# A change to a kernel

A Trainium2 kernel in raw Bass. Each change is traced through the code before it is run; then its result is given, and at the end why.

## The inputs

The reference program's inputs, by name, type and shape:

~~~text
x: float32 [16, 64, 256]
ctx_1024: float32 [16, 1601, 256]
L0_xattn_Wq: float32 [256, 256]
L0_xattn_bq: float32 [256]
L0_xattn_Wk: float32 [256, 256]
L0_xattn_bk: float32 [256]
L0_xattn_Wv: float32 [256, 256]
L0_xattn_bv: float32 [256]
L0_xattn_Wo: float32 [256, 256]
L0_xattn_bo: float32 [256]
L0_attn_weight_q: float32 [256, 256]
L0_attn_weight_k: float32 [256, 256]
L0_attn_weight_v: float32 [256, 256]
L0_attn_theta: float32 [256]
L0_ffn_in_proj_w: float32 [768, 256]
L0_ffn_in_proj_b: float32 [768]
L0_ffn_out_proj_w: float32 [256, 256]
L0_ffn_out_proj_b: float32 [256]
L0_ffn_ln1_g: float32 [256]
L0_ffn_ln1_b: float32 [256]
L0_ffn_ln2_g: float32 [256]
L0_ffn_ln2_b: float32 [256]
L0_ffn_wg: float32 [256, 8]
L0_ffn_w1: float32 [8, 256, 1024]
L0_ffn_b1: float32 [8, 1024]
L0_ffn_w2: float32 [8, 1024, 256]
L0_ffn_b2: float32 [8, 256]
L1_xattn_norm_w: float32 [256]
L1_xattn_norm_b: float32 [256]
L1_xattn_norm1_w: float32 [256]
L1_xattn_norm1_b: float32 [256]
L1_xattn_Wq: float32 [256, 256]
L1_xattn_bq: float32 [256]
L1_xattn_Wk: float32 [256, 256]
L1_xattn_bk: float32 [256]
L1_xattn_Wv: float32 [256, 256]
L1_xattn_bv: float32 [256]
L1_xattn_Wo: float32 [256, 256]
L1_xattn_bo: float32 [256]
L1_attn_input_weights: float32 [256, 256]
L1_attn_xis: float32 [256]
L1_attn_proj_matrix: float32 [256, 256]
L1_ffn_q_node_w: float32 [15, 256]
L1_ffn_q_node_b: float32 [15]
L1_ffn_q_w1: float32 [16, 256, 64]
L1_ffn_q_b1: float32 [16, 64]
L1_ffn_q_w2: float32 [16, 64, 256]
L1_ffn_q_b2: float32 [16, 256]
L1_ffn_k_node_w: float32 [15, 256]
L1_ffn_k_node_b: float32 [15]
L1_ffn_k_w1: float32 [16, 256, 64]
L1_ffn_k_b1: float32 [16, 64]
L1_ffn_k_w2: float32 [16, 64, 256]
L1_ffn_k_b2: float32 [16, 256]
L1_ffn_v_node_w: float32 [15, 256]
L1_ffn_v_node_b: float32 [15]
L1_ffn_v_w1: float32 [16, 256, 64]
L1_ffn_v_b1: float32 [16, 64]
L1_ffn_v_w2: float32 [16, 64, 256]
L1_ffn_v_b2: float32 [16, 256]
~~~

## The kernel

This version passes the check below. Parts that the changes do not touch are left out, as marked.

~~~python
from contextlib import ExitStack
import concourse.bass as bass
import numpy as np
from concourse import mybir
F32 = mybir.dt.float32
BF16 = mybir.dt.bfloat16
F32R = mybir.dt.float32r
ALU = mybir.AluOpType
ACT = mybir.ActivationFunctionType
X = mybir.AxisListType.X
XY = mybir.AxisListType.XY
B, L, D = 16, 64, 256
S = 1601
P = 128
N = B * L
NT = N // P
KD = D // P
NC = -(-S // P)
# ... lines 19 to 24 left out
EPS = 1e-5
# ... lines 26 to 29 left out
H1, HD1 = 16, 16
NLEAF, NNODE, DEPTH, TREES = 16, 15, 4, 3
HALF = N // 2
PACKS = {
# ... lines 34 to 37 left out
    "pb1": [("mha_wqT", 512), ("mha_wkT", 512), ("mha_wvT", 512), ("mha_bq", 2), ("mha_bk", 2),
           ("mha_bv", 256), ("mha_mask", 2 * P), ("mha_woT", 512), ("mha_bo", 256),
# ... lines 40 to 48 stand in the diff
}
WIDTH = {k: sum(n for _, n in v) for k, v in PACKS.items()}
# ... lines 51 to 62 left out
        self.nc, self.sig = nc, None
        self.psum = ctx.enter_context(nc.psum_tensor("psum", [P, 8, 512], F32))
        self.params, self.packs = {}, {}
    def tensor(self, ctx, name, shape, dt=F32):
        return ctx.enter_context(self.nc.sbuf_tensor(name, shape, dt))
    def phase(self, build, *args):
        self.sig = Signals(self.nc)
        build(self, *args)
        self.sig.close()
    def load_pack(self, ctx, pack):
        tile = self.tensor(ctx, pack, [P, WIDTH[pack]])
        self.packs[pack] = tile
        at = 0
        for name, n in PACKS[pack]:
            self.params[name] = tile[:, at:at + n]
            at += n
        return tile
    def p(self, name):
        return self.params[name]
    def w(self, name):
        return self.params[name].rearrange("p (k n) -> p k n", k=KD)
def natural(dram):
    return dram.rearrange("(t b) l d -> (b l) t d", t=NT)
def norm_vector(dve, sig, tag, scratch, src, dst, ready=(), gain=None, shift=None):
    stats, moments, var, std, rstd = scratch
# ... lines 88 to 109 left out
def norm_scalar(act, sig, tag, scratch):
    act.wait_ge(sig(f"{tag}_var"), 1)
    act.activation(scratch[3][:, :], scratch[2][:, :], ACT.Sqrt).then_inc(sig(f"{tag}_std"), 1)
def turn_tensor(pe, core, tag, src, first, ready, free=()):
    for s, v in free:
        pe.wait_ge(s, v)
    for c in range(2):
        for s, each in ready:
            pe.wait_ge(s, 4 * (c + 1) if each else 1)
        for k in range(KD):
            for j in range(4):
                last = pe.transpose(core.psum[:, first + 2 * c + k, j * P:(j + 1) * P],
                                    src[:, 4 * c + j, k * P:(k + 1) * P], core.p("ident"))
            last.then_inc(core.sig(f"{tag}_ps"), 1)
# ... lines 124 to 127 left out
def turn_scalar(act, core, tag, dst, first, group=False, affine=None):
    for c in range(2):
        act.wait_ge(core.sig(f"{tag}_ps"), 2 * c + 1)
        out, bank = dst[:, 0, c * HALF:(c + 1) * HALF], core.psum[:, first + 2 * c, :]
        if group:
            out, bank = by_group(dst, 0, c), grouped(bank)
        if affine:
            last = act.activation(out, bank, ACT.Identity, bias=affine[1][:, 0:1], scale=affine[0][:, 0:1])
        else:
            last = act.activation(out, bank, ACT.Copy)
        last.then_inc(core.sig(f"{tag}_a"), 1)
def turn_vector(dve, core, tag, dst, first, group=False, affine=None):
    for c in range(2):
        dve.wait_ge(core.sig(f"{tag}_ps"), 2 * c + 2)
        out, bank = dst[:, 1, c * HALF:(c + 1) * HALF], core.psum[:, first + 2 * c + 1, :]
        if group:
            out, bank = by_group(dst, 1, c), grouped(bank)
        if affine:
            last = dve.tensor_scalar(out, bank, affine[0][:, 1:2], affine[1][:, 1:2], ALU.mult, ALU.add)
        else:
            last = dve.tensor_copy(out, bank)
        last.then_inc(core.sig(f"{tag}_d"), 1)
def project_tensor(pe, core, tag, weight, src, first, src_tag, free=(), ready=()):
    for s, v in tuple(free) + tuple(ready):
        pe.wait_ge(s, v)
    for c in range(2):
        pe.wait_ge(core.sig(f"{src_tag}_a"), c + 1)
        pe.wait_ge(core.sig(f"{src_tag}_d"), c + 1)
        for m in range(KD):
            for k in range(KD):
                last = pe.matmul(core.psum[:, first + 2 * c + m, :], weight[:, k, m * P:(m + 1) * P],
                                 src[:, k, c * HALF:(c + 1) * HALF], start=(k == 0), stop=(k == KD - 1))
            last.then_inc(core.sig(f"{tag}_ps"), 1)
def project_scalar(act, core, tag, dst, first, bias=None, scale=1.0):
    for c in range(2):
        act.wait_ge(core.sig(f"{tag}_ps"), 2 * c + 1)
        b = 0.0 if bias is None else bias[:, 0:1]
        act.activation(dst[:, 0, c * HALF:(c + 1) * HALF], core.psum[:, first + 2 * c, :],
                       ACT.Identity, bias=b, scale=scale).then_inc(core.sig(f"{tag}_a"), 1)
def project_vector(dve, core, tag, dst, first, bias, op=ALU.add):
    for c in range(2):
        dve.wait_ge(core.sig(f"{tag}_ps"), 2 * c + 2)
        dve.tensor_scalar(dst[:, 1, c * HALF:(c + 1) * HALF], core.psum[:, first + 2 * c + 1, :],
                          bias[:, 1:2], None, op).then_inc(core.sig(f"{tag}_d"), 1)
def both(sig, tag, v=2):
    return [(sig(f"{tag}_a"), v), (sig(f"{tag}_d"), v)]
# ... lines 174 to 185 left out
def scratch_of(core, ctx, name):
    return (core.tensor(ctx, f"{name}_stats", [P, NT, 6]), core.tensor(ctx, f"{name}_moments", [P, NT, 2]),
            core.tensor(ctx, f"{name}_var", [P, NT]), core.tensor(ctx, f"{name}_std", [P, NT]),
            core.tensor(ctx, f"{name}_rstd", [P, NT]))
def phase_topk_read(core, x, drams, cstats):
    nc, sig, ps = core.nc, core.sig, core.psum
    with ExitStack() as ctx:
        ctx_rows, ctxT = drams["ctx_rows"], drams["ctxT"]
        params = core.load_pack(ctx, "pa")
        scratch = scratch_of(core, ctx, "a_ln")
# ... lines 196 to 215 left out
        T_BANK, V_BANK, SUM_BANK = 4, 6, 7
        SHARE = 4
        ones = core.tensor(ctx, "a_ones", [P, 1])
        negmean = core.tensor(ctx, "a_negmean", [P, 2, 2 * SHARE])
        spread = core.tensor(ctx, "a_spread", [P, 2 * SHARE])
# ... lines 221 to 497 left out
    nc, sig, ps = core.nc, core.sig, core.psum
    with ExitStack() as ctx:
        scratch = scratch_of(core, ctx, "b_ln")
# ... lines 501 to 587 left out
    nc, sig, ps = core.nc, core.sig, core.psum
    G, J = 8, 8
    with ExitStack() as ctx:
        params = core.load_pack(ctx, "pb1")
        scratch = scratch_of(core, ctx, "m_ln")
        scratch2 = scratch_of(core, ctx, "m_ln2")
# ... lines 594 to 760 left out
    nc, sig, ps = core.nc, core.sig, core.psum
    with ExitStack() as ctx:
        scratch = scratch_of(core, ctx, "c_ln")
# ... lines 764 to 776 left out
        part = [core.tensor(ctx, f"c_part{c}", [P, NT, D], F32R) for c in "HL"]
# ... lines 778 to 969 left out
def phase_heads_read(core, x, drams):
    nc, sig, ps = core.nc, core.sig, core.psum
    SE = S + S % 2
    CHUNKS = [(0, 4), (4, 7), (7, 10), (10, NC)]
    SPANS = [(P * a, min(P * z, SE) - P * a) for a, z in CHUNKS]
    UNITS = [(0, 402), (402, 400), (802, 400), (1202, 400)]
# ... lines 976 to 979 left out
    ORDER = LOWER + UPPER
    FILLS, KEYS = len(ORDER), 8
    GROUPS = [(c, c + 1) if c + 1 < NC else (c,) for c in range(0, NC, 2)]
# ... lines 983 to 986 left out
    HIGH_AT = {1: (0, 1), 3: (2,), 6: (3,)}
# ... lines 988 to 997 stand in the diff
        return P if c < NC - 1 else SL
    def key_number(n):
        return sum(kind == "k" for kind, _, _ in ORDER[:n + 1])
# ... lines 1001 to 1011 stand in the diff
        bv = core.tensor(ctx, "d_bv", [P, KD])
        raw = core.tensor(ctx, "d_raw", [P, KD, SE])
        rowstd = core.tensor(ctx, "d_rowstd", [P, SE])
        rowsT = core.tensor(ctx, "d_rowsT", [P, 2, KD, SE], F32R)
        stage = core.tensor(ctx, "d_stage", [P, 2, 2, SE], F32R)
        stack = core.tensor(ctx, "d_stack", [P, 2, 4, SE], F32R)
        queries = core.tensor(ctx, "d_queries", [P, 2, 4, P], F32R)
        val = core.tensor(ctx, "d_val", [P, 2, NC, D])
        QT = core.tensor(ctx, "d_QT", [P, KD, N])
# ... lines 1021 to 1024 left out
        invT, on = weight[:, 0, :], weight[:, 1:3, :]
        flat = ring[:, :, :].rearrange("p s n -> p (s n)")
        sums = ring[:, 4:8, :].rearrange("p (e u) n -> p e u n", e=2)
# ... lines 1028 to 1036 stand in the diff
        nat2 = flat[:, 0:NT * D].rearrange("p (t d) -> p t d", t=NT)
# ... lines 1038 to 1045 stand in the diff
            return ps[0:B * QL, f, :].rearrange("p (r h d) -> p r h d", r=2, h=H1)
        def batches(eng, one):
            for b in range(B):
                one(b // 2, b % 2, rows=b < B - 2, fills=b < B - 1)
        def wait(eng, name, value):
            if value > 0:
                eng.wait_ge(sig(name), value)
        def slot_of(u, m, c):
# ... lines 1054 to 1070 stand in the diff
                  .then_inc(sig(f"d_raw_in{q}"), 16)
            def load_stack(b, m):
# ... lines 1073 to 1110 stand in the diff
            batch(-1, now=False, last_quarter=False)
            for b in range(B - 3):
# ... lines 1113 to 1124 left out
        def scale_rows(eng, b, q, done):
            s0, w = SPANS[q]
            wait(eng, f"d_raw_in{q}", 16 * b + 16)
            if q == 0:
                wait(eng, "d_rowstd_in", 16 * b + 16)
# ... lines 1130 to 1155 stand in the diff
                low_rows(pool, 1, q)
            def add(b, u, m, c):
# ... lines 1158 to 1166 left out
                    .then_inc(sig("d_sums_p"), 1)
            def gather_heads(b, m):
# ... lines 1169 to 1174 stand in the diff
                for h in range(2):
                    wait(pool, "d_gathered", 3 * n + h + 1)
# ... lines 1177 to 1180 left out
            def batch(i, u, rows=True, fills=True):
                b = 2 * i + u
                first = b == 0
                for m in range(2):
                    for g, chunks in enumerate(GROUPS):
# ... lines 1186 to 1218 stand in the diff
                before = (b, n - 2) if n >= 2 else (b - 1, FILLS + n - 2)
                if ORDER[before[1]][0] == "k":
                    wait(pe, "d_lows", KEYS * before[0] + key_number(before[1]))
                else:
# ... lines 1223 to 1229 stand in the diff
                        last = pe.matmul(ps[:, bank, 0:w], wk[:, a, k, j * P:(j + 1) * P], rowsT[:, c, k, s0:s0 + w],
# ... lines 1231 to 1237 stand in the diff
                            last = pe.matmul(ps[0:w, bank, (c % 2) * D:(c % 2 + 1) * D],
                                             rowsT[:, f, k, c * P:c * P + w], wv[:, e, k, :],
                                             start=((k, e, f) == steps[0]), stop=((k, e, f) == steps[-1]))
                last.then_inc(sig("d_fill_ps"), 1)
            def find_top(b, m, v):
                n, j = 2 * b + m, v // 4
                s0, w = UNITS[v % 4]
                if v == 0:
                    wait(pe, f"d_queries_in{m}", 48 * (b + 1))
# ... lines 1247 to 1249 left out
                wait(pe, "d_top", TOPS * n + v - 1)
# ... lines 1251 to 1294 left out
            def batch(i, u, rows=True, fills=True):
                b = 2 * i + u
                first = b == 0
                for m in range(2):
                    nxt = (b, 1) if m == 0 else (b + 1, 0)
                    ahead = fills or m == 0
                    for g, chunks in enumerate(GROUPS):
# ... lines 1302 to 1318 left out
                        if g == DEN_AT and (m or not first):
# ... lines 1320 to 1337 stand in the diff
            batches(pe, batch)
            weigh(B - 1, 1, 1, NC - 1)
            denominators(B - 1, 1)
            pe.wait_ge(sig("d_gathered"), 3 * QUADS)
            for r in range(HD1):
                for m in range(KD):
                    last = pe.transpose(ps[0:B * QL, r // 2, (r % 2) * D + m * P:(r % 2) * D + (m + 1) * P],
# ... lines 1345 to 1350 stand in the diff
        def _(act):
# ... lines 1352 to 1358 stand in the diff
                act.activation(rowsT[:, 0, :, s0:s0 + w], raw[:, :, s0:s0 + w], ACT.Copy).then_inc(sig("d_rows"), 1)
            def take_fill(b, u, n):
                bank = F_BANK + (FILLS * u + n) % 2
                kind, j, q = ORDER[n]
                wait(act, "d_fill_ps", FILLS * b + n + 1)
                if kind == "k":
                    s0, w = SPANS[q]
                    act.activation(stage[:, j, 0, s0:s0 + w], ps[:, bank, 0:w], ACT.Identity, bias=bk[:, j:j + 1])\
                       .then_inc(sig("d_fill"), 1)
                else:
                    c = 2 * j
                    if c + 1 < NC:
                        act.activation(val[:, u, c:c + 2, :], two(ps[:, bank, :]), ACT.Copy).then_inc(sig("d_fill"), 1)
                    else:
                        act.activation(val[0:SL, u, c, :], ps[0:SL, bank, 0:D], ACT.Copy).then_inc(sig("d_fill"), 1)
            def exp(b, u, m, c):
# ... lines 1375 to 1381 left out
                else:
                    wait(act, "d_sums_d", LAST_D * n0 + VECTOR_ADDS[max(c0, 1)])
                act.activation(ring[0:w, slot_of(u, m, c), :], ps[0:w, S_BANK + (m + c) % 2, :], ACT.Exp)\
                   .then_inc(sig("d_exp"), 1)
            def batch(i, u, rows=True, fills=True):
                b = 2 * i + u
                for m in range(2):
                    for g, chunks in enumerate(GROUPS):
                        for c in chunks:
                            exp(b, u, m, c)
                        if fills:
                            for n in FILL_AT[m].get(g, ()):
                                take_fill(b + 1, 1 - u, n)
# ... lines 1395 to 1462 stand in the diff
                    bank = F_BANK + (FILLS * u + n) % 2
                    s0, w = SPANS[q]
                    wait(dve, "d_fill", FILLS * b + n + 1)
                    dve.scalar_tensor_tensor(stage[:, m, 1, s0:s0 + w], ps[:, bank, 0:w], bk[:, m:m + 1],
                                             stage[:, m, 0, s0:s0 + w].bitcast(F32), ALU.add, ALU.subtract)\
                       .then_inc(sig("d_lows"), 1)
            def take_top(b, m, v):
                n = 2 * b + m
                s0, w = UNITS[v % 4]
                wait(dve, "d_top_ps", TOPS * n + v + 1)
                dve.tensor_reduce(top[:, m, v:v + 1], ps[:, M_BANK + v % 2, 0:min(w, S - s0)], X, ALU.max)\
                   .then_inc(sig("d_top"), 1)
            def take_max(b, m):
                n = 2 * b + m
                wait(dve, "d_top", TOPS * (n + 1))
# ... lines 1478 to 1497 left out
            def take_heads(b, m):
# ... lines 1499 to 1501 left out
                dve.reciprocal(invT[:, :], ps[:, V_BANK + m, P:2 * P]).then_inc(sig("d_inv"), 1)
                wait(dve, "d_gathered", 3 * (n - 1))
                wait(dve, "d_inv", n + 1)
                dve.tensor_tensor(on[:, m, :], ps[:, V_BANK + m, 0:P], invT[:, :], ALU.mult).then_inc(sig("d_on"), 1)
            def before(b, u, m):
                return (b, u, 0) if m else (b - 1, 1 - u, 1)
            def batch(i, u, rows=True, fills=True):
                b = 2 * i + u
                first = b == 0
                for m in range(2):
                    nxt = (b, 1) if m == 0 else (b + 1, 0)
                    ahead = fills or m == 0
                    for g, chunks in enumerate(GROUPS):
# ... lines 1515 to 1519 left out
                        if g == HEADS_AT and (m or not first):
# ... lines 1521 to 1528 stand in the diff
                                take_top(*nxt, v)
                        if ahead and g == max(TOP_AT):
# ... lines 1531 to 1549 stand in the diff
            add(B - 1, 1, 1, NC - 1)
            take_heads(B - 1, 1)
            for f in range(1, HD1 // 2, 2):
                dve.wait_ge(sig("d_mixed_ps"), f + 1)
# ... lines 1554 to 1559 stand in the diff
                dve.wait_ge(sig("d_proj_ps"), i + 1)
# ... lines 1561 to 1567 left out
    nc, sig, ps = core.nc, core.sig, core.psum
    with ExitStack() as ctx:
        params = core.load_pack(ctx, "pe")
        scratch = scratch_of(core, ctx, "e_ln")
# ... lines 1572 to 1576 left out
        half = core.tensor(ctx, "e_half", [P, D])
# ... lines 1578 to 1655 left out
def phase_trees(core, x, drams):
    nc, sig, ps = core.nc, core.sig, core.psum
    HC = 8
    with ExitStack() as ctx:
        params = core.load_pack(ctx, "pf")
        scratch = scratch_of(core, ctx, "f_ln")
# ... lines 1662 to 1675 left out
        own = core.tensor(ctx, "f_own", [P, 2, HALF])
# ... lines 1677 to 1869 left out
        def _(dve):
# ... lines 1871 to 1916 left out
            for i in range(2):
# ... lines 1918 to 1923 left out
                dve.tensor_reduce(negmax[:, tiles], s[:, i, :, :], X, ALU.max, negate=True).then_inc(sig("f_negmax"), 1)
# ... lines 1925 to 1928 left out
            for i in range(2):
                tiles = slice(4 * i, 4 * i + 4)
                dve.wait_ge(sig("f_exp"), i + 1)
                dve.tensor_reduce(total[:, tiles], s[:, i, :, :], X, ALU.add).then_inc(sig("f_total"), 1)
                dve.wait_ge(sig("f_total"), i + 1)
                dve.reciprocal(inv[:, tiles], total[:, tiles]).then_inc(sig("f_inv"), 1)
# ... lines 1935 to 1942 left out
def perceiver(nc, drams, out):
# ... lines 1944 to 1950 stand in the diff
        with ExitStack() as early:
# ... lines 1952 to 1961 left out
    sig = core.sig
# ... lines 1963 to 1989 left out
    same = (i // L) == (j // L)
# ... lines 1991 to 2017 left out
    own = (p[:, None] // HD1 == np.arange(8)[None, :]) | ((p[:, None] + 64) % P // HD1 == np.arange(8)[None, :])
# ... lines 2019 to 2035 left out
    for pack, parts in PACKS.items():
# ... lines 2037 to 2039 left out
    ctx = a["ctx_1024"]
# ... lines 2041 to 2054 left out
    drams = {}
    for name, a in arrays.items():
        arrays[name] = np.ascontiguousarray(a)
        drams[name] = nc.dram_tensor(name + "_dram", a.shape, mybir.dt.from_np(a.dtype), kind="ExternalInput").ap()
# ... lines 2059 to 2063 left out
~~~

## The check

Each version is built for the chip and then run in the instruction-level simulator with its race detector on. The run must end, and the outputs must be finite and agree with the reference within bounds. A version can fail by a data race, a semaphore race, a deadlock, NaN or inf, wrong values, a read of memory that it has not written, or a refusal by the build. The simulator fills memory that was never written with NaN and refuses most reads of bytes that still belong to an earlier tile. The race detector takes semaphore waits and drains, with what follows from them, as order. Queue order serves between TensorE's matmuls and transposes, except in the row-tile case below; on another engine it does not order a compute instruction's write after an earlier compute instruction's read, whatever the distance. It also counts as data races, when nothing orders them, two engines on one PSUM bank and 32-partition quadrant, reads included; two matmuls from different row tiles of one tiling mode into one bank and quadrant; and two Pool instructions in which different Q7 cores both read or both write the same 16 partitions, the cores being counted from each operand's start partition. A wait on an engine's compute instruction covers its earlier compute instructions. Most reads of SBUF or PSUM bytes last written under another tensor's name are refused, padding included.

## Change 1, to the kernel above

~~~diff
--- before.py
+++ after.py
@@ -40,9 +40,9 @@
            ("ln1_g", 256), ("ln1_b", 256)],
     "pc": [("moe_wg", 16), ("moe_prefer", 8), ("moe_base", 8), ("moe_tri", P), ("moe_ones", P),
            ("moe_iota", E * CAP), ("moe_b1", E * FC), ("moe_b2", E * D), ("ln2_g", 256), ("ln2_b", 256)],
-    "pd": [("n_wcol", 2), ("n_bcol", 2), ("n1_wcol", 2), ("n1_bcol", 2),
-           ("l1_wq", 512), ("l1_wk", 512), ("l1_wv", 512), ("l1_wo", 512), ("l1_bq", 2), ("l1_bk", 2),
-           ("l1_bv", 2), ("l1_bo", 256), ("head_mask", 8), ("parity", 2)],
+    "pd0": [("n_wcol", 2), ("n_bcol", 2), ("parity", 2), ("l1_bk", 2), ("l1_bv", 2), ("l1_wk", 512), ("l1_wv", 512)],
+    "pd1": [("l1_bq", 2), ("l1_wq", 512)],
+    "pd2": [("n1_wcol", 2), ("n1_bcol", 2), ("l1_wo", 512), ("l1_bo", 256), ("head_mask", 8)],
     "pe": [("rf_gsT", 512), ("rf_iwT", 512), ("rf_ab", 256), ("rf_abcol", 2)],
     "pf": [("ff_nodes", 2 * TREES * NNODE), ("ff_nodeb", TREES * NNODE), ("ff_b1", TREES * 8), ("ff_b2", TREES * 256),
            ("ff_leaf", 8 * P), ("pair_mask", P)],
@@ -988,10 +988,11 @@
     LOW_AT = {1: (0,), 2: (1,), 4: (2,), 6: (3,)}
     TOPS = 16
     TOP_AT = {2: (0, 6), 3: (6, 12), 4: (12, 16)}
-    SHIFT_AT, DEN_AT, HEADS_AT, GATHER_AT = 5, 0, 1, 6
+    SHIFT_AT, DEN_AT, HEADS_AT, OWN_AT, GATHER_AT = 5, 0, 1, 4, 6
     POOL_ADDS = {3: 1, 4: 2, 5: 3, 6: 4, 7: 5, 8: 6, 9: 7}
     VECTOR_ADDS = {1: 1, 10: 2, 11: 3, 12: 4}
     LAST_P, LAST_D = len(POOL_ADDS), len(VECTOR_ADDS)
+    TILES = [(0,), (4, 5, 6, 7), (1, 2, 3)]
     S_BANK, M_BANK, V_BANK, F_BANK = 0, 2, 4, 6
     PRODUCTS = [(0, 0), (0, 1), (1, 0)]
     def width(c):
@@ -1001,11 +1002,15 @@
     def quarter_of(chunk):
         return [chunk < z for _, z in CHUNKS].index(True)
     with ExitStack() as ctx:
-        params = core.load_pack(ctx, "pd")
-        scratch, scratch2, scratch3 = (scratch_of(core, ctx, f"d_ln{i}") for i in range(3))
+        for pack in ("pd0", "pd1", "pd2"):
+            core.load_pack(ctx, pack)
+        scratch, scratch3 = (scratch_of(core, ctx, f"d_ln{i}") for i in (0, 2))
+        gain, spread, std2 = (core.tensor(ctx, f"d_{name}", [P, NT]) for name in ("gain", "spread", "std2"))
         ones = core.tensor(ctx, "d_ones", [P, P])
-        own = core.tensor(ctx, "d_own", [P, 2])
+        half = core.tensor(ctx, "d_half", [P, 2, L])
         mask = core.tensor(ctx, "d_mask", [P, 2, L])
+        own = core.tensor(ctx, "d_own", [P, 2, 2, L])
+        ownHL = core.tensor(ctx, "d_ownHL", [P, 2, 2, P], F32R)
         wk = core.tensor(ctx, "d_wk", [P, 2, KD, D], F32R)
         wv = core.tensor(ctx, "d_wv", [P, 2, KD, D], F32R)
         bk = core.tensor(ctx, "d_bk", [P, KD])
@@ -1028,9 +1033,7 @@
         other = val[:, 1, :, :].rearrange("p c d -> p (c d)")
         nat = flat[:, 0:NT * D].rearrange("p (t d) -> p t d", t=NT)
         natT = other[:, 0:KD * N].rearrange("p (k n) -> p k n", k=KD)
-        ownH = stack[:, 1, :, :].rearrange("p j s -> p (j s)")
-        ownL = flat.bitcast(F32R)
-        QW = 2 * N
+        scaled = flat[:, NT * D:NT * D + 4 * D].rearrange("p (w k n) -> p w k n", w=2, k=KD)
         QL = L // HD1
         mixed = val[:, :, :, :].rearrange("p u c d -> p (u c d)")[0:B * QL, 0:H1 * D]\
             .rearrange("p (h r d) -> p h r d", h=H1, r=HD1)
@@ -1038,8 +1041,6 @@
         res = flat[:, NT * D:2 * NT * D].rearrange("p (t d) -> p t d", t=NT)
         outT = QT
         block = ctx.enter_context(nc.Block())
-        def by_head(T):
-            return T[:, 0:2 * QW].rearrange("p (m b h q) -> p m b h q", m=KD, b=B, h=2)
         def mixed_pair(f):
             return mixed[:, :, 2 * f:2 * f + 2, :].rearrange("p h r d -> p r h d")
         def bank_pair(f):
@@ -1054,17 +1055,20 @@
             return (2 * u + m + c) % 4
         @block.sync
         def _(sp):
-            sp.dma_start(params[:, :], drams["pd"]).then_inc(sig("d_params_in"), 16)
+            def load_params(pack):
+                sp.dma_start(core.packs[pack][:, :], drams[pack]).then_inc(sig(f"d_{pack}_in"), 16)
             def load_stds(b):
-                if isinstance(b, int) and b <= 1:
-                    wait(sp, "d_scaled0", 4 * b)
-                else:
-                    wait(sp, "d_scaled", 4 * (b - 1))
+                if b == 1:
+                    for q in range(4):
+                        sp.wait_ge(sig(f"d_scaled0{q}"), 1)
+                wait(sp, "d_scaled", 4 * (b - 1))
                 sp.dma_start(rowstd[:, :], drams["row_stds"][bass.ds(b, 1), 0:SE].partition_broadcast(P)
                              .rearrange("p b s -> p (b s)")).then_inc(sig("d_rowstd_in"), 16)
             def load_rows(b, q):
                 s0, w = SPANS[q]
-                wait(sp, "d_rowlows", 4 * (b - 1) + q + 1)
+                if b == 1:
+                    sp.wait_ge(sig(f"d_rowlows0{q}"), 1)
+                wait(sp, "d_rowlows", 4 * (b - 2) + q + 1)
                 w = min(w, S - s0)
                 sp.dma_start(raw[:, :, s0:s0 + w],
                              drams["ctxT"][bass.ds(b, 1)].rearrange("b (k p) s -> p (b k) s", p=P)[:, :, s0:s0 + w])\
@@ -1073,38 +1077,47 @@
                 n = 2 * b + m
                 wait(sp, "d_lows", 4 * n + 4)
                 wait(sp, "d_s_ps", NC * (n - 1))
-                for part, r in ((0, 0), (0, 32), (1, 64)):
-                    sp.dma_start(queries[r:r + 32, m, :, :].bitcast(F32),
-                                 drams["queries"][part, m, :, bass.ds(b * P, P)].rearrange("(j r) n -> r j n", r=32))\
-                      .then_inc(sig(f"d_queries_in{m}"), 16)
                 for j in range(4):
                     for part, r in ((0, 0), (1, 32), (0, 64)):
                         sp.dma_start(stack[r:r + 32, m, j, :].bitcast(F32),
                                      stage[32 * j:32 * j + 32, m, part, :].bitcast(F32))\
                           .then_inc(sig(f"d_stack_in{m}{j}"), 16)
+                sp.wait_ge(sig(f"d_own_out{m}"), 16 * (b + 1))
+                for part, r in ((0, 0), (0, 32), (1, 64)):
+                    sp.dma_start(queries[r:r + 32, m, :, :].bitcast(F32),
+                                 drams["queries"][n, part].rearrange("(j r) n -> r j n", r=32))\
+                      .then_inc(sig(f"d_queries_in{m}"), 16)
+            def store_own(b, m):
+                n = 2 * b + m
+                wait(sp, "d_own", n + 1)
+                sp.dma_start(drams["queries"][n].rearrange("c p n -> p c n"), ownHL[:, m, :, :].bitcast(F32))\
+                  .then_inc(sig(f"d_own_out{m}"), 16)
             def batch(b, now=True, last_quarter=True, after=True, ahead=True):
                 if now:
                     load_stack(b, 1)
                 if last_quarter:
                     load_rows(b + 2, 3)
+                if now and after:
+                    store_own(b + 1, 0)
                 if after:
                     load_stack(b + 1, 0)
                 if ahead:
                     load_stds(b + 3)
                     for q in range(3):
                         load_rows(b + 3, q)
+                if after:
+                    store_own(b + 1, 1)
+            load_params("pd0")
             load_stds(0)
-            for q in range(4):
+            load_rows(0, 0)
+            load_params("pd1")
+            for q in range(1, 4):
                 load_rows(0, q)
+            load_params("pd2")
+            store_own(0, 0)
             load_stds(1)
             for q in range(4):
                 load_rows(1, q)
-            sp.wait_ge(sig("d_own"), 4)
-            for part, src in enumerate((ownH, ownL)):
-                sp.dma_start(drams["queries"][part].rearrange("m p n -> p m n"),
-                             src[:, 0:2 * QW].rearrange("p (m n) -> p m n", m=KD).bitcast(F32))\
-                  .then_inc(sig("d_own_out"), 16)
-            sp.wait_ge(sig("d_own_out"), 32)
             sp.wait_ge(sig("d_marks"), 1)
             sp.dma_start(stack[MARKS, 1, :, :].bitcast(F32), stack[MARKS, 0, :, :].bitcast(F32))\
               .then_inc(sig("d_marks_in"), 16)
@@ -1130,26 +1143,55 @@
             eng.tensor_tensor(raw[:, :, s0:s0 + w], raw[:, :, s0:s0 + w],
                               rowstd[:, s0:s0 + w].unsqueeze(1).broadcast_to([P, KD, w]), ALU.mult)\
                .then_inc(sig(done), 1)
-        def low_rows(eng, b, q):
+        def low_rows(eng, b, q, done="d_rowlows"):
             s0, w = SPANS[q]
             wait(eng, "d_rows", 4 * b + q + 1)
             eng.tensor_tensor(rowsT[:, 1, :, s0:s0 + w], raw[:, :, s0:s0 + w],
-                              rowsT[:, 0, :, s0:s0 + w].bitcast(F32), ALU.subtract).then_inc(sig("d_rowlows"), 1)
+                              rowsT[:, 0, :, s0:s0 + w].bitcast(F32), ALU.subtract).then_inc(sig(done), 1)
+        def wait_lows(eng, b, q):
+            if b == 0:
+                eng.wait_ge(sig(f"d_rowlows0{q}"), 1)
+            else:
+                wait(eng, "d_rowlows", 4 * (b - 1) + q + 1)
         @block.gpsimd
         def _(pool):
             pool.memset(ones[:, :], 1.0).then_inc(sig("d_ones"), 1)
             pool.memset(raw[:, :, S:SE], 0.0).then_inc(sig("d_pad"), 1)
-            pool.wait_ge(sig("d_params_in"), 16)
-            pool.tensor_scalar(own[:, :], core.p("parity"), HD1 ** -0.5, None, ALU.mult).then_inc(sig("d_half"), 1)
-            pool.wait_ge(sig("d_half"), 1)
+            pool.wait_ge(sig("d_pd0_in"), 16)
+            pool.tensor_scalar(half[:, :, :], core.p("parity").unsqueeze(2).broadcast_to([P, 2, L]), HD1 ** -0.5, None,
+                               ALU.mult).then_inc(sig("d_masks"), 1)
+            pool.wait_ge(sig("d_masks"), 1)
+            pool.tensor_copy(mask[:, :, :], core.p("parity").unsqueeze(2).broadcast_to([P, 2, L])).then_inc(sig("d_masks"), 1)
+            pool.wait_ge(sig("d_masks"), 2)
+            def own_queries(b, m):
+                n = 2 * b + m
+                cols = slice(b * L, (b + 1) * L)
+                if n == 0:
+                    for s, v in both(sig, "d_Q0", 1):
+                        pool.wait_ge(s, v)
+                elif n == 4:
+                    for s, v in both(sig, "d_QT"):
+                        pool.wait_ge(s, v)
+                pool.tensor_tensor(own[:, m, :, :], QT[:, m, cols].unsqueeze(1).broadcast_to([P, 2, L]), half[:, :, :],
+                                   ALU.mult).then_inc(sig("d_own_whole"), 1)
+            def own_lows(b, m):
+                n = 2 * b + m
+                wait(pool, "d_ownH", n + 1)
+                pool.tensor_tensor(ownHL[:, m, 1, :], own[:, m, :, :].rearrange("p h q -> p (h q)"),
+                                   ownHL[:, m, 0, :].bitcast(F32), ALU.subtract).then_inc(sig("d_own"), 1)
+            for q in (2, 3):
+                scale_rows(pool, 0, q, f"d_scaled0{q}")
+            own_queries(0, 0)
+            own_lows(0, 0)
+            for q in (2, 3):
+                low_rows(pool, 0, q, f"d_rowlows0{q}")
+            own_queries(0, 1)
+            own_lows(0, 1)
+            pool.wait_ge(sig("d_own"), 2)
             pool.tensor_copy(stack[MARKS, 0, :, :],
                              core.p("ident")[MARKS, MARKS].unsqueeze(2).broadcast_to([4, 4, SE]))\
                 .then_inc(sig("d_marks"), 1)
             pool.wait_ge(sig("d_marks"), 1)
-            pool.tensor_copy(mask[:, :, :], core.p("parity").unsqueeze(2).broadcast_to([P, 2, L])).then_inc(sig("d_mask"), 1)
-            pool.wait_ge(sig("d_mask"), 1)
-            for q in range(4):
-                low_rows(pool, 0, q)
             for q in range(4):
                 scale_rows(pool, 1, q, "d_scaled")
             for q in range(4):
@@ -1169,6 +1211,7 @@
                 n = 2 * b + m
                 cols = bass.ds(b * L, L)
                 wait(pool, "d_on", n + 1)
+                wait(pool, "d_QT_bv", n + 1)
                 wait(pool, "d_gathered", 3 * n)
                 pool.tensor_tensor(on[:, m, :], on[:, m, :], mask[:, :, :].rearrange("p h q -> p (h q)"), ALU.mult)\
                     .then_inc(sig("d_gathered"), 1)
@@ -1186,33 +1229,36 @@
                         for c in GROUPS[g - 1] if g else ():
                             if c in POOL_ADDS:
                                 add(b, u, m, c)
+                        if fills and g == OWN_AT:
+                            own_queries(b + 1, m)
                         if g == GATHER_AT and (m or not first):
                             gather_heads(*before(b, m))
+                        if fills and g == GATHER_AT:
+                            own_lows(b + 1, m)
                         if rows and m == 0:
                             for q in SCALE_AT.get(g, ()):
                                 scale_rows(pool, b + 2, q, "d_scaled")
                         if rows and m == 1:
                             for q in LOW_AT.get(g, ()):
                                 low_rows(pool, b + 2, q)
-            pool.wait_ge(sig("d_QT_bv"), 2)
             batches(pool, batch)
             gather_heads(B - 1, 1)
         @block.tensor
         def _(pe):
-            pe.wait_ge(sig("d_params_in"), 16)
+            pe.wait_ge(sig("d_pd0_in"), 16)
+            pe.wait_ge(sig("d_ones"), 1)
+            for n in range(2):
+                pe.wait_ge(sig("d_gained"), 2 * n + 2)
+                for k in range(KD):
+                    last = pe.matmul(ps[:, V_BANK + 1 + n, 0:D], ones[:, :], scaled[:, n, k, :],
+                                     start=(k == 0), stop=(k == KD - 1))
+                last.then_inc(sig("d_colsum_ps"), 1)
             for w, col in (("l1_wk", 0), ("l1_wv", 2)):
                 for m in range(KD):
                     for k in range(KD):
                         last = pe.matmul(ps[:, V_BANK, col + m:col + m + 1], core.w(w)[:, k, m * P:(m + 1) * P],
                                          core.p("n_bcol")[:, k:k + 1], start=(k == 0), stop=(k == KD - 1))
             last.then_inc(sig("d_shift_ps"), 1)
-            pe.wait_ge(sig("d_ones"), 1)
-            pe.wait_ge(sig("d_gained"), 4)
-            for n, w in enumerate(("l1_wk", "l1_wv")):
-                for k in range(KD):
-                    last = pe.matmul(ps[:, V_BANK + 1 + n, 0:D], ones[:, :], core.w(w)[:, k, :],
-                                     start=(k == 0), stop=(k == KD - 1))
-                last.then_inc(sig("d_colsum_ps"), 1)
             def fill(b, u, n):
                 bank = F_BANK + (FILLS * u + n) % 2
                 kind, j, q = ORDER[n]
@@ -1223,7 +1269,7 @@
                     wait(pe, "d_fill", FILLS * before[0] + before[1] + 1)
                 if kind == "k":
                     if j == 0:
-                        wait(pe, "d_rowlows", 4 * b + q + 1)
+                        wait_lows(pe, b, q)
                     s0, w = SPANS[q]
                     steps = [(k, a, c) for k in range(KD) for a, c in PRODUCTS]
                     for k, a, c in steps:
@@ -1231,7 +1277,7 @@
                                          start=((k, a, c) == steps[0]), stop=((k, a, c) == steps[-1]))
                 else:
                     for c in range(2 * j, min(2 * j + 2, NC)):
-                        wait(pe, "d_rowlows", 4 * b + quarter_of(c) + 1)
+                        wait_lows(pe, b, quarter_of(c))
                         w = P if c < NC - 1 else SL + S % 2
                         steps = [(k, e, f) for k in range(KD) for e, f in PRODUCTS]
                         for k, e, f in steps:
@@ -1320,18 +1366,47 @@
                             denominators(*before(b, u, m)[::2])
                         for v in tops[4:6]:
                             find_top(*nxt, v)
-            turn_tensor(pe, core, "d_natT", nat, 0, [(sig("d_ln1_out"), True)])
-            for n in range(FILLS):
-                if n == 2:
-                    project_tensor(pe, core, "d_QT", core.w("l1_wq"), natT, 0, "d_natT", ready=both(sig, "d_natT"))
-                if n == 0:
-                    pe.wait_ge(sig("d_weights"), 4)
-                    pe.wait_ge(sig("d_shifts"), 2)
+            def turn(tiles, first, tag, v):
+                pe.wait_ge(sig("d_ln1_out"), tiles[-1] + 1)
+                for k in range(KD):
+                    for i, t in enumerate(tiles):
+                        last = pe.transpose(ps[:, first + k, i * P:(i + 1) * P], nat[:, t, k * P:(k + 1) * P],
+                                            core.p("ident"))
+                    last.then_inc(sig(f"{tag}_ps"), 1)
+            def project(tiles, first, src, v, tag):
+                for s, n in both(sig, src, v):
+                    pe.wait_ge(s, n)
+                cols = slice(tiles[0] * P, (tiles[-1] + 1) * P)
+                for m in range(KD):
+                    for k in range(KD):
+                        last = pe.matmul(ps[:, first + m, 0:len(tiles) * P], core.w("l1_wq")[:, k, m * P:(m + 1) * P],
+                                         natT[:, k, cols], start=(k == 0), stop=(k == KD - 1))
+                    last.then_inc(sig(f"{tag}_ps"), 1)
+            turn(TILES[0], 0, "d_n0", 1)
+            pe.wait_ge(sig("d_pd1_in"), 16)
+            project(TILES[0], 2, "d_n0", 1, "d_Q0")
+            pe.wait_ge(sig("d_weights"), 4)
+            pe.wait_ge(sig("d_shifts"), 1)
+            for n in range(4):
+                fill(0, 0, n)
+            turn(TILES[1], 0, "d_natT", 1)
+            for s, v in both(sig, "d_Q0", 1):
+                pe.wait_ge(s, v)
+            turn(TILES[2], 2, "d_natT", 2)
+            for n in range(4, 6):
+                fill(0, 0, n)
+            project(TILES[1], 0, "d_natT", 1, "d_QT")
+            for n in range(6, 8):
+                fill(0, 0, n)
+            project(TILES[2], 2, "d_natT", 2, "d_QT")
+            for n in range(8, 11):
                 fill(0, 0, n)
             for s, v in both(sig, "d_QT"):
                 pe.wait_ge(s, v)
-            for v in range(TOPS):
-                find_top(0, 0, v)
+            for n in range(11, FILLS):
+                fill(0, 0, n)
+                for v in range(4 * (n - 11), 4 * (n - 11) + 4):
+                    find_top(0, 0, v)
             shift(0, 0)
             pe.wait_ge(sig("d_marks"), 1)
             pe.wait_ge(sig("d_marks_in"), 16)
@@ -1345,6 +1420,7 @@
                                         QT[:, m, r:N:HD1], core.p("ident"))
                 if r % 2:
                     last.then_inc(sig("d_mixed_ps"), 1)
+            pe.wait_ge(sig("d_pd2_in"), 16)
             turn_tensor(pe, core, "d_outT", nat2, 4, [(sig("d_ln2_out"), True)])
             rows_tensor(pe, core, "d_proj", outT, core.w("l1_wo"), 0, both(sig, "d_outT"))
         @block.scalar
@@ -1352,7 +1428,7 @@
             def rows_of(b, q):
                 s0, w = SPANS[q]
                 if b == 0:
-                    act.wait_ge(sig("d_scaled0"), q + 1)
+                    act.wait_ge(sig(f"d_scaled0{q}"), 1)
                 else:
                     wait(act, "d_scaled", 4 * (b - 1) + q + 1)
                     wait(act, "d_fill_ps", FILLS * (b - 1) + RELEASED[q])
@@ -1395,68 +1471,131 @@
                         if rows and m == 1:
                             for q in HIGH_AT.get(g, ()):
                                 rows_of(b + 2, q)
-            act.wait_ge(sig("d_params_in"), 16)
-            act.wait_ge(sig("d_shift_ps"), 1)
+                        if fills and g == OWN_AT:
+                            own_highs(b + 1, m)
+            def own_highs(b, m):
+                n = 2 * b + m
+                cols = slice(b * L, (b + 1) * L)
+                wait(act, "d_own_whole", n + 1)
+                wait(act, f"d_own_out{m}", 16 * b)
+                act.activation(ownHL[:, m, 0, :], own[:, m, :, :].rearrange("p h q -> p (h q)"), ACT.Copy)\
+                   .then_inc(sig("d_ownH"), 1)
+                act.activation(QT[:, m, cols], QT[:, m, cols], ACT.Identity, bias=bv[:, m:m + 1])\
+                   .then_inc(sig("d_QT_bv"), 1)
+            def turn(tiles, first, tag, v):
+                act.wait_ge(sig(f"{tag}_ps"), 2 * v - 1)
+                cols = slice(tiles[0] * P, (tiles[-1] + 1) * P)
+                act.activation(natT[:, 0, cols], ps[:, first, 0:len(tiles) * P], ACT.Identity,
+                               bias=core.p("n_bcol")[:, 0:1], scale=core.p("n_wcol")[:, 0:1]).then_inc(sig(f"{tag}_a"), 1)
+            def project(tiles, first, tag, v):
+                act.wait_ge(sig(f"{tag}_ps"), 2 * v - 1)
+                cols = slice(tiles[0] * P, (tiles[-1] + 1) * P)
+                act.activation(QT[:, 0, cols], ps[:, first, 0:len(tiles) * P], ACT.Identity,
+                               bias=core.p("l1_bq")[:, 0:1]).then_inc(sig(f"{tag}_a"), 1)
+            norm_scalar(act, sig, "d_ln0", scratch)
+            act.wait_ge(sig("d_pd0_in"), 16)
             for n, w in enumerate(("l1_wk", "l1_wv")):
                 for k in range(KD):
-                    act.activation(core.w(w)[:, k, :], core.w(w)[:, k, :], ACT.Copy, scale=core.p("n_wcol")[:, k:k + 1])\
+                    act.activation(scaled[:, n, k, :], core.w(w)[:, k, :], ACT.Copy, scale=core.p("n_wcol")[:, k:k + 1])\
                        .then_inc(sig("d_gained"), 1)
-            norm_scalar(act, sig, "d_ln0", scratch)
-            for n, (dst, w) in enumerate(((wk, "l1_wk"), (wv, "l1_wv"))):
+            act.wait_ge(sig("d_spread"), 3)
+            act.activation(std2[:, :], spread[:, :], ACT.Sqrt).then_inc(sig("d_std2"), 1)
+            for n, dst in enumerate((wk, wv)):
                 act.wait_ge(sig("d_centred"), n + 1)
-                act.activation(dst[:, 0, :, :], core.w(w), ACT.Copy).then_inc(sig("d_weights_high"), 1)
-            norm_scalar(act, sig, "d_ln1", scratch2)
+                act.activation(dst[:, 0, :, :], scaled[:, n, :, :], ACT.Copy).then_inc(sig("d_weights_high"), 1)
+            turn(TILES[0], 0, "d_n0", 1)
             act.wait_ge(sig("d_pad"), 1)
             rows_of(0, 0)
-            turn_scalar(act, core, "d_natT", natT, 0, affine=(core.p("n_wcol"), core.p("n_bcol")))
-            act.wait_ge(sig("d_half"), 1)
-            act.wait_ge(sig("d_shifts"), 2)
-            for q in range(1, 4):
-                rows_of(0, q)
-            for n in range(FILLS):
-                if n == 2:
-                    project_scalar(act, core, "d_QT", QT, 0, core.p("l1_bq"))
-                    for s, v in both(sig, "d_QT"):
-                        act.wait_ge(s, v)
-                    for h in range(2):
-                        act.activation(by_head(ownH)[:, :, :, h, :],
-                                       QT[:, :, :].rearrange("p m (b q) -> p m b q", b=B), ACT.Copy,
-                                       scale=own[:, h:h + 1]).then_inc(sig("d_ownH"), 1)
+            project(TILES[0], 2, "d_Q0", 1)
+            rows_of(0, 1)
+            own_highs(0, 0)
+            act.wait_ge(sig("d_shifts"), 1)
+            take_fill(0, 0, 0)
+            rows_of(0, 2)
+            take_fill(0, 0, 1)
+            rows_of(0, 3)
+            own_highs(0, 1)
+            for n in range(2, 4):
+                take_fill(0, 0, n)
+            turn(TILES[1], 0, "d_natT", 1)
+            turn(TILES[2], 2, "d_natT", 2)
+            for n in range(4, 6):
+                take_fill(0, 0, n)
+            project(TILES[1], 0, "d_QT", 1)
+            for n in range(6, 8):
+                take_fill(0, 0, n)
+            project(TILES[2], 2, "d_QT", 2)
+            for n in range(8, FILLS):
                 take_fill(0, 0, n)
                 for q, at in enumerate(RELEASED):
                     if n + 1 == at:
                         rows_of(1, q)
-            act.wait_ge(sig("d_own"), 4)
-            for m in range(KD):
-                act.activation(QT[:, m, :], QT[:, m, :], ACT.Identity, bias=bv[:, m:m + 1]).then_inc(sig("d_QT_bv"), 1)
             batches(act, batch)
             for f in range(0, HD1 // 2, 2):
                 act.wait_ge(sig("d_mixed_ps"), f + 1)
                 act.activation(mixed_pair(f), bank_pair(f), ACT.Copy).then_inc(sig("d_mixed_a"), 1)
             norm_scalar(act, sig, "d_ln2", scratch3)
+            act.wait_ge(sig("d_pd2_in"), 16)
             turn_scalar(act, core, "d_outT", outT, 4, affine=(core.p("n1_wcol"), core.p("n1_bcol")))
         @block.vector
         def _(dve):
-            norm_vector(dve, sig, "d_ln0", scratch, x, nat)
-            dve.wait_ge(sig("d_shift_ps"), 1)
-            dve.tensor_tensor(bk[:, :], ps[:, V_BANK, 0:2], core.p("l1_bk"), ALU.add).then_inc(sig("d_shifts"), 1)
-            dve.tensor_tensor(bv[:, :], ps[:, V_BANK, 2:4], core.p("l1_bv"), ALU.add).then_inc(sig("d_shifts"), 1)
-            for n, w in enumerate(("l1_wk", "l1_wv")):
+            stats, moments, var, std, rstd = scratch
+            for t in range(NT):
+                dve.bn_stats(stats[:, t, :], x[:, t, :]).then_inc(sig("d_ln0_stats"), 1)
+            for t in range(NT):
+                dve.wait_ge(sig("d_ln0_stats"), t + 1)
+                dve.bn_aggr(moments[:, t, :], stats[:, t, :]).then_inc(sig("d_ln0_moments"), 1)
+            dve.wait_ge(sig("d_ln0_moments"), NT)
+            dve.tensor_scalar(var[:, :], moments[:, :, 1], EPS, None, ALU.add).then_inc(sig("d_ln0_var"), 1)
+            dve.wait_ge(sig("d_ln0_std"), 1)
+            dve.reciprocal(rstd[:, :], std[:, :]).then_inc(sig("d_ln0_rstd"), 1)
+            dve.wait_ge(sig("d_ln0_rstd"), 1)
+            dve.tensor_tensor(spread[:, :], moments[:, :, 1], rstd[:, :], ALU.mult).then_inc(sig("d_spread"), 1)
+            dve.wait_ge(sig("d_spread"), 1)
+            dve.tensor_tensor(spread[:, :], spread[:, :], rstd[:, :], ALU.mult).then_inc(sig("d_spread"), 1)
+            dve.wait_ge(sig("d_spread"), 2)
+            dve.tensor_scalar(spread[:, :], spread[:, :], EPS, None, ALU.add).then_inc(sig("d_spread"), 1)
+            for n in range(2):
                 dve.wait_ge(sig("d_colsum_ps"), n + 1)
-                dve.scalar_tensor_tensor(core.w(w), ps[:, V_BANK + 1 + n, 0:D].unsqueeze(1).broadcast_to([P, KD, D]),
-                                         -1.0 / D, core.w(w), ALU.mult, ALU.add).then_inc(sig("d_centred"), 1)
-            for n, (dst, w) in enumerate(((wk, "l1_wk"), (wv, "l1_wv"))):
+                dve.scalar_tensor_tensor(scaled[:, n, :, :], ps[:, V_BANK + 1 + n, 0:D].unsqueeze(1).broadcast_to([P, KD, D]),
+                                         -1.0 / D, scaled[:, n, :, :], ALU.mult, ALU.add).then_inc(sig("d_centred"), 1)
+                if n == 0:
+                    dve.wait_ge(sig("d_std2"), 1)
+                    dve.reciprocal(std2[:, :], std2[:, :]).then_inc(sig("d_rstd2"), 1)
+                    dve.wait_ge(sig("d_rstd2"), 1)
+                    dve.tensor_tensor(gain[:, :], std2[:, :], rstd[:, :], ALU.mult).then_inc(sig("d_gain"), 1)
+                    dve.wait_ge(sig("d_gain"), 1)
+                    dve.tensor_scalar(nat[:, 0, :], x[:, 0, :], moments[:, 0, 0:1], gain[:, 0:1],
+                                      ALU.subtract, ALU.mult).then_inc(sig("d_ln1_out"), 1)
+            for n, dst in enumerate((wk, wv)):
                 dve.wait_ge(sig("d_weights_high"), n + 1)
                 for k in range(KD):
-                    dve.tensor_tensor(dst[:, 1, k, :], core.w(w)[:, k, :], dst[:, 0, k, :].bitcast(F32), ALU.subtract)\
+                    dve.tensor_tensor(dst[:, 1, k, :], scaled[:, n, k, :], dst[:, 0, k, :].bitcast(F32), ALU.subtract)\
                        .then_inc(sig("d_weights"), 1)
-            norm_vector(dve, sig, "d_ln1", scratch2, nat, nat, [(sig("d_ln0_out"), NT)])
+            def turn(tiles, first, tag, v):
+                dve.wait_ge(sig(f"{tag}_ps"), 2 * v)
+                cols = slice(tiles[0] * P, (tiles[-1] + 1) * P)
+                dve.tensor_scalar(natT[:, 1, cols], ps[:, first + 1, 0:len(tiles) * P], core.p("n_wcol")[:, 1:2],
+                                  core.p("n_bcol")[:, 1:2], ALU.mult, ALU.add).then_inc(sig(f"{tag}_d"), 1)
+            def project(tiles, first, tag, v):
+                dve.wait_ge(sig(f"{tag}_ps"), 2 * v)
+                cols = slice(tiles[0] * P, (tiles[-1] + 1) * P)
+                dve.tensor_scalar(QT[:, 1, cols], ps[:, first + 1, 0:len(tiles) * P], core.p("l1_bq")[:, 1:2], None,
+                                  ALU.add).then_inc(sig(f"{tag}_d"), 1)
+            turn(TILES[0], 0, "d_n0", 1)
             dve.wait_ge(sig("d_pad"), 1)
             for q in range(2):
-                scale_rows(dve, 0, q, "d_scaled0")
-            turn_vector(dve, core, "d_natT", natT, 0, affine=(core.p("n_wcol"), core.p("n_bcol")))
-            for q in range(2, 4):
-                scale_rows(dve, 0, q, "d_scaled0")
+                scale_rows(dve, 0, q, f"d_scaled0{q}")
+            dve.wait_ge(sig("d_shift_ps"), 1)
+            for n, (dst, bias) in enumerate(((bk, "l1_bk"), (bv, "l1_bv"))):
+                last = dve.tensor_tensor(dst[:, :], ps[:, V_BANK, 2 * n:2 * n + 2], core.p(bias), ALU.add)
+            last.then_inc(sig("d_shifts"), 1)
+            low_rows(dve, 0, 0, "d_rowlows00")
+            project(TILES[0], 2, "d_Q0", 1)
+            low_rows(dve, 0, 1, "d_rowlows01")
+            for t in range(1, NT):
+                dve.tensor_scalar(nat[:, t, :], x[:, t, :], moments[:, t, 0:1], gain[:, t:t + 1],
+                                  ALU.subtract, ALU.mult).then_inc(sig("d_ln1_out"), 1)
             def take_low(b, u, n):
                 kind, m, q = ORDER[n]
                 if kind == "k":
@@ -1521,8 +1660,8 @@
                             take_heads(*before(b, u, m)[::2])
                         for n in lows[1:2]:
                             take_low(b + 1, 1 - u, n)
-                        for c in GROUPS[g - 1] if g else ():
-                            if c in VECTOR_ADDS:
+                        for c in (1,) if g == 0 else GROUPS[g - 1]:
+                            if c in VECTOR_ADDS and (g == 0 or c > 1):
                                 add(b, u, m, c)
                         if ahead and g in TOP_AT:
                             for v in range(*TOP_AT[g]):
@@ -1531,19 +1670,17 @@
                             take_max(*nxt)
                         if ahead and g == SHIFT_AT:
                             take_shift(*nxt)
-            for n in range(FILLS):
-                if n == 2:
-                    project_vector(dve, core, "d_QT", QT, 0, core.p("l1_bq"))
-                    for h in range(2):
-                        dve.wait_ge(sig("d_ownH"), h + 1)
-                        for m in range(KD):
-                            dve.scalar_tensor_tensor(by_head(ownL)[:, m, :, h, :],
-                                                     QT[:, m, :].rearrange("p (b q) -> p b q", b=B), own[:, h:h + 1],
-                                                     by_head(ownH)[:, m, :, h, :].bitcast(F32), ALU.mult, ALU.subtract)\
-                               .then_inc(sig("d_own"), 1)
+            for n in range(4):
                 take_low(0, 0, n)
-            for v in range(TOPS):
-                take_top(0, 0, v)
+            turn(TILES[1], 0, "d_natT", 1)
+            turn(TILES[2], 2, "d_natT", 2)
+            project(TILES[1], 0, "d_QT", 1)
+            project(TILES[2], 2, "d_QT", 2)
+            for n in range(8, FILLS):
+                take_low(0, 0, n)
+                if n >= 11:
+                    for v in range(4 * (n - 11), 4 * (n - 11) + 4):
+                        take_top(0, 0, v)
             take_max(0, 0)
             take_shift(0, 0)
             batches(dve, batch)
@@ -1554,6 +1691,7 @@
                 dve.tensor_copy(mixed_pair(f), bank_pair(f)).then_inc(sig("d_mixed_d"), 1)
             norm_vector(dve, sig, "d_ln2", scratch3, res, nat2, [(sig("d_nat"), 16)])
             turn_vector(dve, core, "d_outT", outT, 4, affine=(core.p("n1_wcol"), core.p("n1_bcol")))
+            dve.wait_ge(sig("d_pd2_in"), 16)
             for t in range(NT):
                 dve.tensor_tensor(res[:, t, :], res[:, t, :], core.p("l1_bo"), ALU.add).then_inc(sig("d_res"), 1)
             for i in range(NT // 2):
@@ -1944,7 +2082,7 @@
     with ExitStack() as ctx:
         core = Core(nc, ctx)
         drams["row_stds"] = nc.dram_tensor("row_stds_dram", (B, NC * P), F32, kind="Internal").ap()
-        drams["queries"] = nc.dram_tensor("queries_dram", (2, KD, P, 2 * N), F32, kind="Internal").ap()
+        drams["queries"] = nc.dram_tensor("queries_dram", (2 * B, 2, P, P), F32, kind="Internal").ap()
         x = core.tensor(ctx, "x", [P, NT, D])
         rstd = core.tensor(ctx, "row_rstd", [P, B * NC])
         core.load_pack(ctx, "pk")
~~~

### Trace

1. The diff in order.
- PACKS: "pd" becomes pd0, pd1, pd2.
- Constants: OWN_AT=4, TILES; new gain, spread, std2, half, own, ownHL; scratch2 is removed.
- Views: `scaled` at flat[2048:3072]; ownH/ownL go.
- SP: three parameter loads, new raw-load waits, store_own per (b,m), queries loaded after the stack.
- Row helpers: per-quarter semaphores for b=0 (`d_scaled0{q}`, `d_rowlows0{q}`).
- Pool: half/mask, own_queries/own_lows, and scale and low of quarters 2 and 3 of b=0.
- PE: column sums from `scaled` (banks 5, 6), shifts (bank 4), turns and projections over banks 0-3, mixed with fills.
- ACT: own_highs, new prologue order. DVE: folded layer norm, quarters 0 and 1, add of chunk 1 moved to g=0.
- DRAM queries is (32,2,128,128).

2. Parameter packs. PE waits `d_pd0_in` before the first weights, `d_pd1_in` before l1_wq, `d_pd2_in` before d_outT. ACT's l1_bq is read after `d_Q0_ps`, which follows pd1. DVE's turn_vector reads n1_wcol before its own pd2 wait, but it first waits `d_outT_ps`, and PE incremented that after waiting pd2. These reads are ordered. No read of head_mask is printed.

3. Layer norm. `spread` goes 1, 2, 3, each step waited; ACT's Sqrt waits 3; DVE waits `d_std2`, then `d_rstd2`, then `d_gain` before nat tile 0. Tiles 1 to 7 bring `d_ln1_out` to 8. PE's turn waits 1 for (0,), 8 for (4..7), 4 for (1,2,3), which are the right counts.

4. PSUM. Turn 0 uses banks 0,1; projection 0 uses 2,3 after `d_n0` both sides. Turn (4..7) reuses 0,1, freed by that same wait. Turn (1,2,3) reuses 2,3 after the `d_Q0` wait. Projection (4..7) writes 0,1 after natT count 1, projection (1,2,3) writes 2,3 after count 2. find_top in 2,3 follows `both(sig,"d_QT")`. Fill bank 6 held column sum 1; the `d_weights >= 4` wait follows `d_centred`. No conflict.

5. Does own_highs(0,0) read bv before `act.wait_ge(sig("d_shifts"), 1)`? It stands ahead of that wait. It waits `d_own_whole >= 1`; pool's own_queries(0,0) waited `d_Q0_d >= 1`, from DVE's project, issued after the shifts. A wait on an engine's compute instruction covers its earlier compute instructions, so bv is ordered.

6. Reuse of own and ownHL. own_queries(b+1,m) overwrites own[:,m], which own_lows(b,m) read. The chain own_lows → `d_own` → store → load of queries → find_top (b,m) → scores → exp → pool's adds of chunks 3 to 7 at g=2..4 precedes own_queries at g=4 (add's wait is in a line left out). own_highs(b+1,m) waits `d_own_out{m} >= 16*(b+1)`, so the store of b is finished; own_lows then waits `d_ownH`. For b=15 there is no next fill. Each store is waited in load_stack before the next to the same semaphore is issued.

7. Prologue progress. ACT: rows_of(0,1), own_highs(0,0), take_fill 0, rows_of(0,2), take_fill 1, rows_of(0,3). Fills 0-3 look like the j=0 keys, so fill 1 needs quarter 1, which DVE supplies after project. Pool's low_rows(0,2) follows own_lows(0,0), which needs only own_highs(0,0). SP's store_own(0,0) precedes load_stack(0,0), and store_own(0,1) needs own_highs(0,1), reachable. No cycle shows.

8. Row loads. b=1 waits `d_rowlows0q`, b=2 waits `d_rowlows >= q+1`, now counting from b=1. load_stds(1) waits all four `d_scaled0{q}`; load_stds(2) waits `d_scaled >= 4`. The counts agree.

9. Now the quarters moved to Pool:
`for q in (2, 3): scale_rows(pool, 0, q, f"d_scaled0{q}")`.
In scale_rows: `wait(eng, f"d_raw_in{q}", 16 * b + 16)` and then `if q == 0: wait(eng, "d_rowstd_in", 16 * b + 16)`. For q=2 Pool waits `d_raw_in2 >= 16` and then reads rowstd[:, s0:s0+w]. Has Pool any other wait that follows the rowstd load? Before this it waits only `d_pd0_in >= 16` and `d_masks`. The pd0 load is issued before load_stds(0) and says nothing about it.

10. Does some other engine carry it over? SP issues load_stds(0), load_rows(0,0), pd1, then load_rows(0,1..3). For b=0, load_rows waits on a negative value, which `wait` drops, so SP never waits `d_rowstd_in`. DVE's q=0 wait does not reach Pool before this read; Pool's first wait on DVE is `d_Q0_d`, later, in own_queries. The old code ran all four quarters of b=0 on DVE with q=0 first, and Pool's steady state also starts with q=0 for each b, so the single wait covered them. Here Pool starts at q=2.

11. Does the raw load's completion cover the earlier rowstd load on the same SP queue? The Trainium skill's DMA page says two DMAs are not ordered by sharing an engine or queue, and the ordering a kernel has is the completion semaphore of the DMA concerned. It also says a semaphore increment is strongly ordered after earlier writes of the same SDMA engine. Both transfers span 128 partitions and probably use all 16 engines, so the chip might come out right; the detector, however, counts waits, and there is none on `d_rowstd_in`. The write of rowstd by DMA and the read by Pool stand unordered.

12. The pad column. scale_rows(pool,0,3) reads raw[..., S] written by Pool's own memset. The `d_masks` waits are on later Pool instructions and cover the memset. Ordered.

13. DVE's add of chunk 1 at g=0: the chunk-1 exp belongs to group 0, and c=1 is skipped at g=1 by `c > 1`, so each addition still happens once. The chunks 1, 10, 11, 12 keep their order. `scaled` lies over the sums slots, but fills wait `d_weights >= 4` before any exp, so it is dead by then.

14. Weighing. Values, banks and counts hold together. The one open place is Pool's read of rowstd for quarters 2 and 3 of b=0, where no wait on `d_rowstd_in` exists; it lies early in the phase on every schedule. The forecast is a data race on rowstd; the doubt is whether the detector lets the later DMA's semaphore on the same queue cover the earlier one.

Verdict before the run: it fails with a data race (chance of passing: 23 in 100).

### Result

The version passed the check. It also gave the right result on a Trainium2 chip.

## Why change 1 passed

A near version failed with a data race:

~~~text
RaceCondition: Serialization hazard (Pool instruction with Q7 core 6 reading SBUF partitions 96-111 then Pool instruction with Q7 core 0 reading SBUF partitions 96-111): the earlier instruction is Pool instruction #28 and engine Pool is only synchronized with Pool instructions through #27 when the current instruction issues; two Q7 cores both reading, or both writing, the same 16 SBUF partitions at the same time can corrupt data and hang the Pool engine (seen on trn2 hardware). Make the Pool engine wait for the earlier instruction's completion before it issues the current one.
Earlier instruction:
[cut]
~~~

From that version to this one:

~~~diff
--- before.py
+++ after.py
@@ -1188,4 +1188,5 @@
             own_queries(0, 1)
             own_lows(0, 1)
+            pool.wait_ge(sig("d_own"), 2)
             pool.tensor_copy(stack[MARKS, 0, :, :],
                              core.p("ident")[MARKS, MARKS].unsqueeze(2).broadcast_to([4, 4, SE]))\
~~~

The place most easily broken is the Pool copy `stack[MARKS, 0, :, :]` from `core.p("ident")[MARKS, MARKS]`, now placed after `own_lows(0, 1)`. The line that keeps it right is `pool.wait_ge(sig("d_own"), 2)`, the only line the near version lacked.

The deciding rule is in the check's text and the message: cores are counted from each operand's start partition, and two cores may not read the same 16 partitions unordered. `own_lows` works over all partitions, so core 6 reads 96-111. Core 0 reading 96-111 fits an operand starting at 96, just past the stack's data rows 0-95, though the value of `MARKS` is not printed.

The message does not name the pair; #28 is likely `own_lows(0, 1)`. That fits "only synchronized ... through #27": its wait `d_ownH >= 2` follows ACT's wait on `d_own_whole >= 2`, which covers Pool through `own_queries(0, 1)` and nothing later. The two `own_lows` calls bring `d_own` to 2, so the added wait covers the last one.

After the copy, `pool.wait_ge(sig("d_marks"), 1)` guards the next full-height Pool instruction. In the earlier kernel `pool.wait_ge(sig("d_half"), 1)` stood directly before this copy.

The trace in hindsight. Step 11 went wrong. It recalled the strongly ordered increment, then set it aside: "the detector, however, counts waits, and there is none on `d_rowstd_in`". That assumed the wait on `d_raw_in2` could not cover the earlier load.

The Trainium skill's DMA page says the increment lands only after every earlier write from that SDMA engine. By its rule for k, both loads have 128 as the slowest dimension on each side, so both use all 16 engines. `load_stds(0)` is issued before `load_rows(0, 2)`, so the full count of 16 implies that rowstd has landed. The same page also advises waiting on the first DMA's own semaphore; by its engine argument, equal engine sets are what make the later count sufficient here. The version passed, so it does not have the race that the trace named.

No step visited `pool.wait_ge(sig("d_own"), 2)` or compared start partitions of neighbouring Pool instructions, although the check states that rule.

To carry over. When Pool work is reordered, compare the start partitions of the Pool operands and find a completion wait or an explicit drain wherever different Q7 cores both read or both write the same 16 partitions. Before calling a DMA unordered, work out which SDMA engines it and the later, waited DMA use.
